# A change to a kernel

A Trainium2 kernel in Tile for eight cores. Each change is traced through the code before it is run; then its result is given, and at the end why.

## The inputs

From the reference program:

~~~python
kernel_name = 'mk_seq_preln_d1_jaxref_r8_ef38d2'
~~~

The reference program's inputs, by name, type and shape, before any split over the cores:

~~~text
L0_attn_x: bfloat16 [4, 512, 128]
L0_attn_Wq: bfloat16 [128, 1024]
L0_attn_Wk: bfloat16 [128, 1024]
L0_attn_Wv: bfloat16 [128, 1024]
L0_attn_Wr: bfloat16 [1024, 128]
L0_ffn_Wqkv: bfloat16 [6, 128, 3072]
L0_ffn_q_scale: bfloat16 [6, 64]
L0_ffn_k_scale: bfloat16 [6, 64]
L0_ffn_Wo: bfloat16 [6, 1024, 128]
L0_ffn_ln_g: bfloat16 [6, 128]
L0_ffn_ln_b: bfloat16 [6, 128]
L0_ffn_W1: bfloat16 [6, 128, 682]
L0_ffn_b1: bfloat16 [6, 682]
L0_ffn_W2: bfloat16 [6, 341, 128]
L0_ffn_b2: bfloat16 [6, 128]
~~~

## The kernel

This version passes the check below. Lines that stand in the diff are not repeated here, as marked.

~~~python
import numpy as np
import ml_dtypes
from concourse import mybir
import concourse.bass as bass
A = mybir.AluOpType
F = mybir.ActivationFunctionType
bf = mybir.dt.bfloat16
# ... lines 8 to 14 stand in the diff
def _consts():
    p = np.arange(128)
    d = p % 32
# ... lines 18 to 52 stand in the diff
    fl[:, 9] = 1e-5
    fl[:, 10] = 0.5 * LN40
    return big, offs, fl
def kernel(tc, ins, outs):
    nc = tc.nc
    out = outs[0]
    X = {k.replace("L0_", ""): v for k, v in ins.items()}
    big, offs, fl = _consts()
    cbig = nc.inline_tensor(big, name="cbig")
    cfl = nc.inline_tensor(fl, name="cfl")
    V, S, P, T = nc.vector, nc.scalar, nc.gpsimd, nc.tensor
    with (
        nc.allow_low_precision(reason="bf16 operands, fp32 accumulation"),
        nc.allow_non_contiguous_dma(reason="weights"),
        tc.tile_pool(name="w", bufs=1) as wp,
        tc.tile_pool(name="act", bufs=2) as ap,
        tc.tile_pool(name="one", bufs=1) as op,
        tc.tile_pool(name="mm", bufs=4, space=PS) as mp,
        tc.tile_pool(name="ss", bufs=2, space=PS) as sp,
    ):
        def mm(name="mm", dt=f32, w=512):
            return mp.tile([128, w], dt, name=name, tag="mm")
        xin = wp.tile([128, 4, 128], bf, name="xin")
        nc.sync.dma_start(out=xin[:], in_=X["attn_x"][0].rearrange("(t p) d -> p t d", p=128))
        cst = wp.tile([128, big.shape[1]], bf, name="cst")
        nc.scalar.dma_start(out=cst[:], in_=cbig[:, :])
        cf = wp.tile([128, 16], f32, name="cf")
        nc.sync.dma_start(out=cf[:], in_=cfl[:, :])
        wq = wp.tile([128, 3, 1024], bf, name="wq")
        for i, n in enumerate(("Wq", "Wk", "Wv")):
            nc.sync.dma_start(out=wq[:, i, :], in_=X["attn_" + n][:, :])
        wr = wp.tile([128, 8, 128], bf, name="wr")
        nc.sync.dma_start(out=wr[:], in_=X["attn_Wr"].rearrange("(b p) d -> p b d", p=128))
# ... lines 86 to 113 stand in the diff
            o, w = offs[n]
            return cst[:, o + lo : o + (w if hi is None else hi)]
        ident = C("id")
        pid = V.partition_id()
        par = V.snap(pid % 2)
        prev = V.snap((pid + 7) % 8)
        flag = wp.tile([128, 1], f32, name="flag")
        V.tensor_copy(out=flag[:], in_=cf[:, bass.ds(pid, 1)])
        nflag = wp.tile([128, 1], f32, name="nflag")
        V.tensor_scalar(out=nflag[:], in0=flag[:], scalar1=-1.0, scalar2=1.0, op0=A.mult, op1=A.add)
        obias = wp.tile([128, 1], f32, name="obias")
# ... lines 125 to 132 stand in the diff
        mv = op.tile([128, 4, 2], f32, name="mv")
        for t in range(4):
            V.bn_stats(out=st[:, t, :], in_=xin[:, t, :])
            V.bn_aggr(out=mv[:, t, :], in_=st[:, t, :])
        lnv = op.tile([128, 4], f32, name="lnv")
        S.activation(lnv[:], mv[:, :, 1], F.Ln, bias=eps)
        rst = op.tile([128, 4], f32, name="rst")
        S.activation(rst[:], lnv[:], F.Exp, scale=-0.5)
        xn = op.tile([128, 4, 128], bf, name="xn")
        for t in range(4):
            V.tensor_scalar(
                out=xn[:, t, :], in0=xin[:, t, :], scalar1=mv[:, t, 0:1], scalar2=rst[:, t : t + 1], op0=A.subtract, op1=A.mult
            )
        pt = mm("pt", bf)
        for t in range(4):
            T.transpose(pt[:, 128 * t : 128 * t + 128], xn[:, t, :], ident)
        xt = op.tile([128, 512], bf, name="xt")
        V.tensor_copy(out=xt[:, 0:256], in_=pt[:, bass.ds(par * 256, 256)])
        V.tensor_copy(out=xt[:, 256:512], in_=pt[:, bass.ds(256 - par * 256, 256)])
        pr = mm("pr", bf)
        for t in range(4):
            T.transpose(pr[:, 128 * t : 128 * t + 128], xin[:, t, :], ident)
        y = wp.tile([128, 256], f32, name="y")
# ... lines 156 to 175 stand in the diff
                    T.matmul(rb[:, 256 * j : 256 * j + 256], C(f"b{2 * hq + j}"), rz[:], start=True, stop=True)
                V.tensor_tensor(
                    out=on[:, 2 * hq : 2 * hq + 2, :],
                    in0=osb[:, 2 * hq : 2 * hq + 2, :],
                    in1=rb[:].rearrange("p (a b) -> p a b", a=2),
                    op=A.mult,
                )
# ... lines 183 to 189 stand in the diff
            if b % 2 == 1:
                V.tensor_copy(out=q1[:, b - 1 : b + 1, :], in_=pq[:].rearrange("p (a b) -> p a b", a=2))
        for kb in range(4):
# ... lines 193 to 199 stand in the diff
            for half in range(2):
                s = sp.tile([128, 2, 512], f32, name="s", tag="s")
                if half == 0:
                    for j in range(2):
                        T.matmul(s[:, j, :], ident, C("m1"), start=True, stop=False)
                for j in range(2):
                    r = slice(64 * j, 64 * j + 64)
# ... lines 207 to 219 stand in the diff
                po = mm("po")
            for kb in range(4):
# ... lines 222 to 228 stand in the diff
                        tile_position=(0, 64 * j),
                    )
            for kb in range(4):
                for j in range(2):
                    h = 2 * hp + j
                    c = h % 4
                    T.matmul(
                        zps[32 * c : 32 * c + 32, 0:256],
                        C(f"zi{h // 4}"),
                        pex[kb // 2][:, j, 256 * (kb % 2) : 256 * (kb % 2) + 256],
                        start=(h // 4 == 0 and kb == 0),
                        stop=(h // 4 == 3 and kb == 3),
                        tile_position=(0, 32 * c),
                    )
            if hp % 2 == 1:
                S.copy(out=osb[:, hp - 1 : hp + 1, :], in_=po[:].rearrange("p (a b) -> p a b", a=2))
        softmax_norm(zps[:, 0:256], 0)
        pw = mm("pw")
# ... lines 247 to 274 stand in the diff
        def exchange(src, n, nm):
            r = wp.tile([128, 8, n], bf, name=nm)
# ... lines 277 to 449 stand in the diff
        for t in range(2):
            T.transpose(pf[:, 128 * t : 128 * t + 128], fb[:, 128 * t : 128 * t + 128], ident)
        fo = op.tile([128, 256], bf, name="fo")
        V.tensor_copy(out=fo[:], in_=pf[:, 0:256])
        every = wp.tile([128, 8, 256], bf, name="every")
        with tc.collective(replica_groups=GROUPS, shared_outs=[every[:]], sems=1) as cc:
            cc.remote_dma_broadcast_einops(every[:], fo[:], remote_sem=cc.sems[0], repeat="R p f -> S p R f")
            cc.wait_inc(cc.sems[0], 16, acquire=[every[:]])
        nc.sync.dma_start(
            out=out[:, :, :].rearrange("a (h t p) d -> p a h t d", p=128, h=2),
            in_=every[:].rearrange("p (a h) (t d) -> p a h t d", h=2, t=2),
        )
~~~

## The check

Each version is built for the chip and then run in the instruction-level simulator with its race detector on. The run must end, and the outputs must be finite and agree with the reference within bounds. A version can fail by a data race, a semaphore race, a deadlock, NaN or inf, wrong values, a read of memory that it has not written, or a refusal by the build. The simulator fills memory that was never written with NaN and refuses most reads of bytes that still belong to an earlier tile. Tile gives a tile its slot at its first write; tiles of one tag take their slots in the order in which the code first writes them, while other ready work may be reordered; a deadlock over slots is found when the kernel is built. The race detector takes semaphore waits and drains, with what follows from them, as order. Queue order serves between TensorE's matmuls and transposes, except in the row-tile case below; on another engine it does not order a compute instruction's write after an earlier compute instruction's read, whatever the distance. It also counts as data races, when nothing orders them, two engines on one PSUM bank and 32-partition quadrant, reads included; two matmuls from different row tiles of one tiling mode into one bank and quadrant; and two Pool instructions in which different Q7 cores both read or both write the same 16 partitions, the cores being counted from each operand's start partition. A wait on an engine's compute instruction covers its earlier compute instructions. Most reads of SBUF or PSUM bytes last written under another tensor's name are refused, padding included.

## Change 1, to the kernel above

~~~diff
--- before.py
+++ after.py
@@ -8,7 +8,6 @@
 f32 = mybir.dt.float32
 PS = bass.MemoryType.PSUM
 GROUPS = [list(range(8))]
-QB = ((0, 96), (96, 96), (192, 64))
 LN40 = 40.0 * float(np.log(2.0))
 def input_shard_spec():
     return {"L0_attn_x": (("core_a", "core_b"), None, None)}
@@ -18,35 +17,31 @@
     t = np.arange(288) - 144.0
     ang = t[None, :] * (10000.0 ** (-d / 32.0))[:, None]
     z = ((2.0 * d + 25.6) / 89.6)[:, None] ** (t[None, :] / 16.0)
-    tabs = [np.cos(ang) * z, np.sin(ang) * z, np.cos(ang) / z, np.sin(ang) / z]
-    kr, qc = p[:, None], np.arange(96)[None, :]
+    items = [("cq", np.cos(ang) * z), ("sq", np.sin(ang) * z), ("ck", np.cos(ang) / z), ("sk", np.sin(ang) / z)]
+    kr, qc = p[:, None], np.arange(64)[None, :]
     m = np.where((qc <= kr) & (qc >= kr - 32), 0.0, -30000.0)
-    m4 = np.tile(m, (1, 4))
+    items.append(("m4", np.tile(m, (1, 8))))
     q = np.arange(256)[None, :]
-    m1 = np.concatenate([np.where(p[:, None] + 128 * kb > q, -400.0, 0.0) for kb in (0, 1)], 1)
-    ident = np.eye(128)
-    ones = np.full((128, 128), 1.0 / 128.0)
-    cols = [*tabs, m4, m1, ident, ones]
+    items.append(("m1", np.concatenate([np.where(p[:, None] + 128 * kb > q, -400.0, 0.0) for kb in (0, 1)], 1)))
+    items.append(("id", np.eye(128)))
+    items.append(("ones", np.full((128, 128), 1.0 / 128.0)))
+    items.append(("cen", np.eye(128) - 1.0 / 128.0))
+    items.append(("one1", np.ones((128, 128))))
     for g in range(4):
-        cols.append(np.tile(((np.arange(32) // 8) == g)[None, :], (128, 1)))
+        items.append((f"zi{g}", np.tile(((np.arange(32) // 8) == g)[None, :], (128, 1))))
     for g in range(4):
-        c = np.arange(64)[None, :] // 4
-        cols.append(c == 4 * g + p[:, None] // 32)
+        items.append((f"e{g}", (np.arange(64)[None, :] // 4) == 4 * g + p[:, None] // 32))
     for s in range(2):
         for g in range(4):
-            c = np.arange(128)[None, :] // 32
-            cols.append(p[:, None] == 64 * s + 4 * (4 * g + c))
+            items.append((f"r{s}{g}", p[:, None] == 64 * s + 4 * (4 * g + np.arange(128)[None, :] // 32)))
     for hp in range(8):
         h = 2 * hp + np.arange(128)[None, :] // 64
-        cols.append(p[:, None] == 32 * (h % 4) + 8 * (h // 4))
-    names = ["cq", "sq", "ck", "sk", "m4", "m1", "id", "ones"]
-    names += [f"zi{g}" for g in range(4)] + [f"e{g}" for g in range(4)]
-    names += [f"r{s}{g}" for s in range(2) for g in range(4)] + [f"b{hp}" for hp in range(8)]
+        items.append((f"b{hp}", p[:, None] == 32 * (h % 4) + 8 * (h // 4)))
     offs, o = {}, 0
-    for n, c in zip(names, cols):
+    for n, c in items:
         offs[n] = (o, c.shape[1])
         o += c.shape[1]
-    big = np.concatenate([np.asarray(c, np.float32) for c in cols], 1).astype(ml_dtypes.bfloat16)
+    big = np.concatenate([np.asarray(c, np.float32) for _, c in items], 1).astype(ml_dtypes.bfloat16)
     fl = np.zeros((128, 16), np.float32)
     fl[:, :8] = np.arange(8)[None, :] % 2
     fl[:, 8] = np.where(p < 32, -30000.0, 0.0)
@@ -86,28 +81,30 @@
         prm = wp.tile([128, 128], bf, name="prm")
         V.memset(prm[:], 0.0)
         rows = [("ffn_ln_g", 0, 128), ("ffn_ln_b", 0, 128), ("ffn_b2", 0, 128)]
-        rows += [("ffn_b1", o, n) for o, n in ((0, 128), (128, 128), (256, 85), (341, 128), (469, 128), (597, 85))]
         for i, (n, o, k) in enumerate(rows):
             nc.sync.dma_start(out=prm[6 * i : 6 * i + 6, :k], in_=X[n][:, o : o + k])
         for i, (n, o) in enumerate((("q", 0), ("q", 32), ("k", 0), ("k", 32))):
             for h in range(4):
                 nc.sync.dma_start(
-                    out=prm[54 + 6 * i : 60 + 6 * i, 32 * h : 32 * h + 32], in_=X[f"ffn_{n}_scale"][:, o : o + 32]
+                    out=prm[18 + 6 * i : 24 + 6 * i, 32 * h : 32 * h + 32], in_=X[f"ffn_{n}_scale"][:, o : o + 32]
                 )
         wv = [wp.tile([128, 1024], bf, name=f"wv{l}") for l in range(6)]
         wqk = [wp.tile([128, 8, 2, 128], bf, name=f"wqk{l}") for l in range(6)]
         wo = [wp.tile([128, 8, 128], bf, name=f"wo{l}") for l in range(6)]
-        w1 = [wp.tile([128, 682], bf, name=f"w1{l}") for l in range(6)]
+        w1 = [wp.tile([128, 2, 384], bf, name=f"w1{l}") for l in range(6)]
+        brow = [wp.tile([1, 768], bf, name=f"brow{l}") for l in range(6)]
         w2 = [wp.tile([128, 3, 128], bf, name=f"w2{l}") for l in range(6)]
         for l in range(6):
-            raw = ap.tile([128, 2048], bf, name="raw")
-            nc.sync.dma_start(out=raw[:], in_=X["ffn_Wqkv"][l][:, 0:2048])
             nc.sync.dma_start(out=wv[l][:], in_=X["ffn_Wqkv"][l][:, 2048:3072])
-            wsrc = raw[:].rearrange("p (g h a d) -> p g a h d", g=8, h=4, a=2)
-            for ab in range(2):
-                P.tensor_copy(out=wqk[l][:, :, ab, :].rearrange("p g (h d) -> p g h d", h=4), in_=wsrc[:, :, ab])
+            for wh in range(2):
+                raw = ap.tile([128, 1024], bf, name="raw")
+                nc.sync.dma_start(out=raw[:], in_=X["ffn_Wqkv"][l][:, 1024 * wh : 1024 * wh + 1024])
+                wsrc = raw[:].rearrange("p (g h a d) -> p g a h d", g=4, h=4, a=2)
+                for ab in range(2):
+                    P.tensor_copy(out=wqk[l][:, 4 * wh : 4 * wh + 4, ab, :].rearrange("p g (h d) -> p g h d", h=4), in_=wsrc[:, :, ab])
             nc.sync.dma_start(out=wo[l][:], in_=X["ffn_Wo"][l].rearrange("(b p) d -> p b d", p=128))
-            nc.sync.dma_start(out=w1[l][:], in_=X["ffn_W1"][l])
+            V.memset(w1[l][:, :, 341:384], 0.0)
+            nc.sync.dma_start(out=w1[l][:, :, 0:341], in_=X["ffn_W1"][l].rearrange("p (a f) -> p a f", a=2))
             nc.sync.dma_start(out=w2[l][:, :2, :], in_=X["ffn_W2"][l][0:256, :].rearrange("(b p) d -> p b d", p=128))
             nc.sync.dma_start(out=w2[l][0:85, 2, :], in_=X["ffn_W2"][l][256:341, :])
         def C(n, lo=0, hi=None):
@@ -125,8 +122,9 @@
         V.tensor_scalar(out=obias[:], in0=flag[:], scalar1=-1.0, scalar2=50.0, op0=A.add, op1=A.mult)
         hm = wp.tile([128, 1], f32, name="hm")
         V.tensor_tensor(out=hm[:], in0=nflag[:], in1=cf[:, 8:9], op=A.mult)
-        mask0 = wp.tile([128, 384], bf, name="mask0")
-        V.tensor_scalar(out=mask0[:], in0=C("m4"), scalar1=hm[:], scalar2=None, op0=A.add)
+        mask0 = wp.tile([128, 512], bf, name="mask0")
+        V.tensor_scalar(out=mask0[:, 0:256], in0=C("m4", 0, 256), scalar1=hm[:], scalar2=None, op0=A.add)
+        V.tensor_copy(out=mask0[:, 256:512], in_=C("m4", 256, 512))
         eps = cf[:, 9:10]
         hln40 = cf[:, 10:11]
         st = op.tile([128, 4, 6], f32, name="st")
@@ -156,20 +154,32 @@
         V.tensor_copy(out=y[:], in_=pr[:, bass.ds(par * 256, 256)])
         pp = mm("pp", bf)
         T.transpose(pp[:, 0:128], prm[:], ident)
-        par_t = wp.tile([128, 78], f32, name="par_t")
-        V.tensor_copy(out=par_t[:], in_=pp[:, 0:78])
+        par_t = wp.tile([128, 42], f32, name="par_t")
+        V.tensor_copy(out=par_t[:], in_=pp[:, 0:42])
+        lnb = wp.tile([128, 6], bf, name="lnb")
+        V.tensor_copy(out=lnb[:], in_=pp[:, 6:12])
+        b1r = wp.tile([1, 6, 768], bf, name="b1r")
+        V.memset(b1r[:], 0.0)
+        nc.sync.dma_start(
+            out=b1r[:].rearrange("p l (a f) -> p l a f", a=2)[:, :, :, 0:341],
+            in_=X["ffn_b1"][:, :].rearrange("l (a f) -> l a f", a=2).unsqueeze(0),
+        )
         def prmcol(i, l):
             return par_t[:, 6 * i + l : 6 * i + l + 1]
-        q1 = op.tile([128, 8, 256], bf, name="q1", tag="qs")
-        k1 = op.tile([128, 8, 512], bf, name="k1", tag="pt3")
-        v1 = op.tile([128, 4, 1024], bf, name="v1", tag="vt")
-        osb = op.tile([128, 8, 256], bf, name="osb")
-        on = op.tile([128, 8, 256], bf, name="on")
-        zall = wp.tile([128, 7, 256], f32, name="zall")
+        q1 = ap.tile([128, 8, 256], bf, name="q1", tag="qk")
+        k1 = [ap.tile([128, 4, 512], bf, name="k1", tag="ptl") for _ in range(2)]
+        v1 = [ap.tile([128, 2, 1024], bf, name="v1", tag="vt") for _ in range(2)]
+        osb = ap.tile([128, 8, 256], bf, name="osb", tag="sqt")
+        on = ap.tile([128, 8, 256], bf, name="on", tag="qk")
+        zall = wp.tile([128, 7, 256], bf, name="zall")
+        def zlog(ps, n, out_bf, stage, o):
+            zl = ap.tile([128, n], f32, name="zl", tag=f"zl{n}")
+            S.activation(zl[:], ps, F.Ln)
+            P.tensor_tensor(out=zall[:, stage, o : o + n], in0=zl[:], in1=zl[:], op=A.mult)
+            S.activation(out_bf, zl[:], F.Exp, scale=-1.0)
         def softmax_norm(zps, stage):
-            S.activation(zall[:, stage, :], zps, F.Ln)
             rz = ap.tile([128, 256], bf, name="rz")
-            S.activation(rz[:], zall[:, stage, :], F.Exp, scale=-1.0)
+            zlog(zps, 256, rz[:], 0, 0)
             for hq in range(4):
                 rb = mm("rb")
                 for j in range(2):
@@ -183,7 +193,7 @@
         for b in range(8):
             pk = mm("pk")
             T.matmul(pk[:], wq[:, 1, 128 * b : 128 * b + 128], xt[:], start=True, stop=True)
-            V.tensor_copy(out=k1[:, b, :], in_=pk[:])
+            V.tensor_copy(out=k1[b // 4][:, b % 4, :], in_=pk[:])
             if b % 2 == 0:
                 pq = mm("pq")
             T.matmul(pq[:, 256 * (b % 2) : 256 * (b % 2) + 256], wq[:, 0, 128 * b : 128 * b + 128], xt[:, 0:256], start=True, stop=True)
@@ -193,7 +203,7 @@
             for c in range(2):
                 pv = mm("pv")
                 T.matmul(pv[:], xt[:, 128 * kb : 128 * kb + 128], wq[:, 2, 512 * c : 512 * c + 512], start=True, stop=True)
-                V.tensor_copy(out=v1[:, kb, 512 * c : 512 * c + 512], in_=pv[:])
+                V.tensor_copy(out=v1[kb // 2][:, kb % 2, 512 * c : 512 * c + 512], in_=pv[:])
         zps = mm("zps")
         for hp in range(8):
             pex = []
@@ -207,13 +217,13 @@
                     for kb in range(2):
                         T.matmul(
                             s[:, j, 256 * kb : 256 * kb + 256],
-                            k1[r, hp, 256 * half + 128 * kb : 256 * half + 128 * kb + 128],
+                            k1[hp // 4][r, hp % 4, 256 * half + 128 * kb : 256 * half + 128 * kb + 128],
                             q1[r, hp, :],
                             start=(half == 1 and kb == 0),
                             stop=(kb == 1),
                             tile_position=(64 * j, 0),
                         )
-                pe = ap.tile([128, 2, 512], bf, name="pe", tag=("nn", "m1")[half])
+                pe = ap.tile([128, 2, 512], bf, name="pe", tag=("nn128", "m1128")[half])
                 S.activation(pe[:], s[:], F.Exp, scale=0.125, bias=obias[:] if half else 0.0)
                 pex.append(pe)
             if hp % 2 == 0:
@@ -222,7 +232,7 @@
                 for j in range(2):
                     T.matmul(
                         po[64 * j : 64 * j + 64, 256 * (hp % 2) : 256 * (hp % 2) + 256],
-                        v1[:, kb, 128 * hp + 64 * j : 128 * hp + 64 * j + 64],
+                        v1[kb // 2][:, kb % 2, 128 * hp + 64 * j : 128 * hp + 64 * j + 64],
                         pex[kb // 2][:, j, 256 * (kb % 2) : 256 * (kb % 2) + 256],
                         start=(kb == 0),
                         stop=(kb == 3),
@@ -247,28 +257,29 @@
         for b in range(8):
             T.matmul(pw[:, 0:256], wr[:, b, :], on[:, b, :], start=(b == 0), stop=(b == 7))
         V.tensor_tensor(out=y[:], in0=pw[:, 0:256], in1=y[:], op=A.add)
-        def ln_stats(src_bf):
+        def ln_feat(src_bf, n, gain, dst):
             pm = mm("pm")
-            T.matmul(pm[:, 0:256], C("ones"), src_bf, start=True, stop=True)
-            xc = ap.tile([128, 256], bf, name="xc")
-            V.tensor_tensor(out=xc[:], in0=src_bf, in1=pm[:, 0:256], op=A.subtract)
-            sq = ap.tile([128, 256], bf, name="sq")
-            V.tensor_tensor(out=sq[:], in0=xc[:], in1=xc[:], op=A.mult)
-            T.matmul(pm[:, 256:512], C("ones"), sq[:], start=True, stop=True)
-            lv = ap.tile([128, 256], f32, name="lv")
-            S.activation(lv[:], pm[:, 256:512], F.Ln, bias=eps)
-            rs = ap.tile([128, 256], f32, name="rs")
+            T.matmul(pm[:, 0:n], C("cen"), src_bf, start=True, stop=True)
+            sq = ap.tile([128, n], bf, name="sq")
+            S.activation(sq[:], pm[:, 0:n], F.Square)
+            pvr = mm("pvr")
+            T.matmul(pvr[:, 0:n], C("ones"), sq[:], start=True, stop=True)
+            lv = ap.tile([128, n], f32, name="lv")
+            S.activation(lv[:], pvr[:, 0:n], F.Ln, bias=eps)
+            rs = ap.tile([128, n], f32, name="rs")
             S.activation(rs[:], lv[:], F.Exp, scale=-0.5)
-            return xc, rs
+            if gain is None:
+                V.tensor_tensor(out=dst, in0=pm[:, 0:n], in1=rs[:], op=A.mult)
+            else:
+                V.scalar_tensor_tensor(out=dst, in0=pm[:, 0:n], scalar=gain, in1=rs[:], op0=A.mult, op1=A.mult)
         yb = op.tile([128, 256], bf, name="yb")
         V.tensor_copy(out=yb[:], in_=y[:])
-        xc, rs = ln_stats(yb[:])
         x = wp.tile([128, 256], f32, name="x")
-        xs1 = wp.tile([128, 288], bf, name="xs1")
-        xs2 = wp.tile([128, 256], bf, name="xs2")
-        V.tensor_tensor(out=x[:], in0=xc[:], in1=rs[:], op=A.mult)
-        V.tensor_copy(out=xs1[0:64, 32:288], in_=x[0:64, :])
-        V.tensor_copy(out=xs1[64:128, 33:288], in_=x[64:128, 0:255])
+        xs1 = [wp.tile([128, 288], bf, name=f"xs1{i}") for i in range(2)]
+        xs2 = [wp.tile([128, 256], bf, name=f"xs2{i}") for i in range(2)]
+        ln_feat(yb[:], 256, None, x[:])
+        V.tensor_copy(out=xs1[0][0:64, 32:288], in_=x[0:64, :])
+        V.tensor_copy(out=xs1[0][64:128, 33:288], in_=x[64:128, 0:255])
         snd = wp.tile([128, 34], bf, name="snd0")
         V.memset(snd[:, 33:34], 0.0)
         V.tensor_copy(out=snd[:, 0:33], in_=x[:, 223:256])
@@ -277,173 +288,219 @@
             with tc.collective(replica_groups=GROUPS, shared_outs=[r[:]], sems=1) as cc:
                 cc.remote_dma_broadcast_einops(r[:], src, remote_sem=cc.sems[0], repeat="R p f -> S p R f")
                 cc.wait_inc(cc.sems[0], 16, acquire=[r[:]])
-            return r
-        ssc = wp.tile([128, 288], f32, name="ssc")
-        V.memset(ssc[:], 1.0)
+            return r[:, bass.ds(prev, 1), :].rearrange("p a b -> p (a b)")
         for l in range(6):
-            tq = ap.tile([128, 4, 256], bf, name="tq")
-            tk = ap.tile([128, 4, 288], bf, name="tk")
-            nqB = ap.tile([128, 2], f32, name="nqB")
-            V.tensor_scalar(out=nqB[:, 0:1], in0=prmcol(10, l), scalar1=-1.0, scalar2=None, op0=A.mult)
-            V.tensor_scalar(out=nqB[:, 1:2], in0=prmcol(12, l), scalar1=-1.0, scalar2=None, op0=A.mult)
-            for t, cn, sn, lo, i, neg in ((tq, "cq", "sq", 32, 9, nqB[:, 0:1]), (tk, "ck", "sk", 0, 11, nqB[:, 1:2])):
-                V.tensor_scalar(out=t[:, 0, :], in0=C(cn, lo), scalar1=prmcol(i, l), scalar2=None, op0=A.mult)
-                V.tensor_scalar(out=t[:, 1, :], in0=C(cn, lo), scalar1=prmcol(i + 1, l), scalar2=None, op0=A.mult)
-                V.tensor_scalar(out=t[:, 2, :], in0=C(sn, lo), scalar1=neg, scalar2=None, op0=A.mult)
-                V.tensor_scalar(out=t[:, 3, :], in0=C(sn, lo), scalar1=prmcol(i, l), scalar2=None, op0=A.mult)
-            r1 = exchange(snd[:], 34, f"r1_{l}")
-            sel = r1[:, bass.ds(prev, 1), :].rearrange("p a b -> p (a b)")
-            V.tensor_scalar(out=xs1[0:64, 0:32], in0=sel[0:64, 1:33], scalar1=flag[0:64], scalar2=None, op0=A.mult)
-            V.tensor_scalar(out=xs1[64:128, 0:33], in0=sel[64:128, 0:33], scalar1=flag[64:128], scalar2=None, op0=A.mult)
-            def wblk(which, g, ab):
-                return wqk[l][:, 4 * which + g, ab, :]
-            qs = op.tile([128, 4, 2, 256], bf, name="qs")
-            ks = op.tile([128, 4, 2, 288], bf, name="ks")
-            q2 = op.tile([128, 4, 2, 256], bf, name="q2")
-            k2 = op.tile([128, 4, 2, 288], bf, name="k2")
+            pbr = mm("pbr")
+            for a in range(2):
+                T.matmul(pbr[0:1, 0:384], lnb[:, l : l + 1], w1[l][:, a, :], start=True, stop=True)
+                V.tensor_tensor(out=brow[l][:, 384 * a : 384 * a + 384], in0=pbr[0:1, 0:384], in1=b1r[:, l, 384 * a : 384 * a + 384], op=A.add)
+        ssc = [wp.tile([128, 160], f32, name=f"ssc{i}") for i in range(2)]
+        for t in ssc:
+            V.memset(t[:], 1.0)
+        def halo_in(l, sel):
+            xs = xs1[l % 2]
+            V.tensor_scalar(out=xs[0:64, 0:32], in0=sel[0:64, 1:33], scalar1=flag[0:64], scalar2=None, op0=A.mult)
+            V.tensor_scalar(out=xs[64:128, 0:33], in0=sel[64:128, 0:33], scalar1=flag[64:128], scalar2=None, op0=A.mult)
+        def front(l, c, kr):
+            xs = xs1[l % 2]
+            src = xs[:, 32 + 128 * c : 160 + 128 * c]
+            raw = ap.tile([128, 2, 2, 4, 128], bf, name="qk")
+            sqt = ap.tile([128, 2, 2, 4, 128], bf, name="sqt")
+            halo = c == 0
+            for wh in range(2):
+                for ab in range(2):
+                    pb = mm("pb")
+                    for g in range(4):
+                        T.matmul(pb[:, 128 * g : 128 * g + 128], wqk[l][:, 4 * wh + g, ab, :], src, start=True, stop=True)
+                    S.copy(out=raw[:, wh, ab].rearrange("p g t -> p (g t)"), in_=pb[:])
+                    S.activation(sqt[:, wh, ab].rearrange("p g t -> p (g t)"), pb[:], F.Square)
+            if halo:
+                rawh = ap.tile([128, 2, 4, 32], bf, name="rawh")
+                sqh = ap.tile([128, 2, 4, 32], bf, name="sqh")
+                ph = mm("ph")
+                for ab in range(2):
+                    for g in range(4):
+                        o = 128 * ab + 32 * g
+                        T.matmul(ph[:, o : o + 32], wqk[l][:, 4 + g, ab, :], xs[:, 0:32], start=True, stop=True)
+                S.copy(out=rawh[:].rearrange("p a g t -> p (a g t)"), in_=ph[:, 0:256])
+                S.activation(sqh[:].rearrange("p a g t -> p (a g t)"), ph[:, 0:256], F.Square)
             pss = mm("pss")
             for g in range(4):
-                for wh, dst, sqd in ((0, qs, q2), (1, ks, k2)):
-                    pb = mm("pb")
+                for ab in range(2):
+                    for wh in range(2):
+                        T.matmul(pss[64 * wh : 64 * wh + 64, 0:128], C(f"e{g}"), sqt[:, wh, ab, g], start=(g + ab == 0), stop=(g + ab == 4), tile_position=(0, 64 * wh))
+            w = 160 if halo else 128
+            if halo:
+                for g in range(4):
                     for ab in range(2):
-                        T.matmul(pb[:, 256 * ab : 256 * ab + 256], wblk(wh, g, ab), xs1[:, 32:288], start=True, stop=True)
-                    lo = 32 * wh
-                    pv3 = pb[:].rearrange("p (a t) -> p a t", a=2)
-                    S.activation(sqd[:, g, :, lo:], pv3, F.Square)
-                    S.copy(out=dst[:, g, :, lo:], in_=pv3)
-            ph = mm("ph")
-            for g in range(4):
+                        T.matmul(pss[64:128, 128:160], C(f"e{g}"), sqh[:, ab, g], start=(g + ab == 0), stop=(g + ab == 4), tile_position=(0, 64))
+                V.tensor_scalar(out=ssc[c][64:128, 128:160], in0=pss[64:128, 128:160], scalar1=1e-24, scalar2=None, op0=A.max)
+            V.tensor_scalar(out=ssc[c][:, 0:128], in0=pss[:, 0:128], scalar1=1e-24, scalar2=None, op0=A.max)
+            rl = ap.tile([128, 160], f32, name="rl")
+            S.activation(rl[:, 0:w], ssc[c][:, 0:w], F.Ln, scale=float(2.0**40))
+            rn = ap.tile([128, 160], bf, name="rn")
+            S.activation(rn[:, 0:w], rl[:, 0:w], F.Exp, scale=-0.5, bias=hln40)
+            qr = ap.tile([128, 2, 4, 128], bf, name="qr")
+            def rotate(srcs, pn, wh, n, col, dst):
+                sfx = f"{n}"
+                nn = ap.tile([128, 2, 4, n], bf, name="nn", tag="nn" + sfx)
                 for ab in range(2):
-                    T.matmul(ph[:, 64 * g + 32 * ab : 64 * g + 32 * ab + 32], wblk(1, g, ab), xs1[:, 0:32], start=True, stop=True)
-            ph4 = ph[:, 0:256].rearrange("p (g a t) -> p g a t", g=4, a=2)
-            S.activation(k2[:, :, :, 0:32], ph4, F.Square)
-            S.copy(out=ks[:, :, :, 0:32], in_=ph4)
-            for g in range(4):
-                for ab in range(2):
-                    T.matmul(pss[0:64, 0:256], C(f"e{g}"), q2[:, g, ab, :], start=(g + ab == 0), stop=(g + ab == 4), tile_position=(0, 0))
-                    T.matmul(pss[64:128, 0:288], C(f"e{g}"), k2[:, g, ab, :], start=(g + ab == 0), stop=(g + ab == 4), tile_position=(0, 64))
-            V.tensor_scalar(out=ssc[0:64, 0:256], in0=pss[0:64, 0:256], scalar1=1e-24, scalar2=None, op0=A.max)
-            V.tensor_scalar(out=ssc[64:128, :], in0=pss[64:128, 0:288], scalar1=1e-24, scalar2=None, op0=A.max)
-            rl = ap.tile([128, 288], f32, name="rl")
-            S.activation(rl[:], ssc[:], F.Ln, scale=float(2.0**40))
-            rn = ap.tile([128, 288], bf, name="rn")
-            S.activation(rn[:], rl[:], F.Exp, scale=-0.5, bias=hln40)
-            vt = op.tile([128, 3, 1024], bf, name="vt")
-            for b, (q0, nq) in enumerate(QB):
-                nk = nq + 32
-                for c in range(2):
+                    V.scalar_tensor_tensor(
+                        out=nn[:, ab].rearrange("p g t -> p (g t)"),
+                        in0=srcs[:, ab].rearrange("p g t -> p (g t)"),
+                        scalar=prmcol(3 + 2 * wh + ab, l),
+                        in1=pn,
+                        op0=A.mult,
+                        op1=A.mult,
+                    )
+                ta = C("qk"[wh] == "q" and "cq" or "ck", col, col + n)
+                tb = C("qk"[wh] == "q" and "sq" or "sk", col, col + n)
+                m1 = ap.tile([128, 2, 4, n], bf, name="m1", tag="m1" + sfx)
+                m2 = ap.tile([128, 2, 4, n], bf, name="m2", tag="m2" + sfx)
+                nf = nn[:].rearrange("p a g t -> p (a g) t")
+                V.tensor_tensor(out=m2[:].rearrange("p a g t -> p (a g) t"), in0=nf, in1=tb.unsqueeze(1).to_broadcast([128, 8, n]), op=A.mult)
+                V.tensor_tensor(out=m1[:].rearrange("p a g t -> p (a g) t"), in0=nf, in1=ta.unsqueeze(1).to_broadcast([128, 8, n]), op=A.mult)
+                P.tensor_tensor(out=dst(0), in0=m1[:, 0], in1=m2[:, 1], op=A.subtract)
+                P.tensor_tensor(out=dst(1), in0=m1[:, 1], in1=m2[:, 0], op=A.add)
+            for wh in range(2):
+                pn = mm("pn")
+                for g in range(4):
+                    T.matmul(pn[:, 128 * g : 128 * g + 128], C(f"r{wh}{g}"), rn[:, 0:128], start=True, stop=True)
+                dst = (lambda ab: qr[:, ab]) if wh == 0 else (lambda ab: kr[:, ab, :, 32 + 128 * c : 160 + 128 * c])
+                rotate(raw[:, wh], pn[:], wh, 128, 32 + 128 * c, dst)
+            if halo:
+                pnh = mm("pnh")
+                for g in range(4):
+                    T.matmul(pnh[:, 32 * g : 32 * g + 32], C(f"r1{g}"), rn[:, 128:160], start=True, stop=True)
+                rotate(rawh, pnh[:, 0:128], 1, 32, 0, lambda ab: kr[:, ab, :, 0:32])
+            return qr
+        def values(l, c):
+            vt = ap.tile([128, 2, 1024], bf, name="vt", tag="vt")
+            for b in range(2):
+                o = 128 * c + 64 * b
+                for h in range(2):
                     pv = mm("pv")
-                    T.matmul(pv[0:nk, :], xs1[:, q0 : q0 + nk], wv[l][:, 512 * c : 512 * c + 512], start=True, stop=True)
-                    V.tensor_copy(out=vt[0:nk, b, 512 * c : 512 * c + 512], in_=pv[0:nk, :])
-            qr = op.tile([128, 4, 2, 256], bf, name="qr")
-            kr = op.tile([128, 4, 2, 288], bf, name="kr")
-            for u in range(2):
-                for wh, src, dst, tb, n in ((0, qs, qr, tq, 256), (1, ks, kr, tk, 288)):
-                    nn = ap.tile([128, 2, 2, n], bf, name="nn", tag="nn")
-                    for gg in range(2):
-                        g = 2 * u + gg
-                        pn = mm("pn")
-                        T.matmul(pn[:, 0:n], C(f"r{wh}{g}"), rn[:, 0:n], start=True, stop=True)
-                        V.tensor_tensor(
-                            out=nn[:, gg], in0=src[:, g], in1=pn[:, 0:n].unsqueeze(1).to_broadcast([128, 2, n]), op=A.mult
-                        )
-                    m1 = ap.tile([128, 2, 2, n], bf, name="m1", tag="m1")
-                    m2 = ap.tile([128, 2, 2, n], bf, name="m2", tag="m2")
-                    for ab in range(2):
-                        V.tensor_tensor(out=m1[:, :, ab], in0=nn[:, :, ab], in1=tb[:, ab, :].unsqueeze(1).to_broadcast([128, 2, n]), op=A.mult)
-                        V.tensor_tensor(out=m2[:, :, ab], in0=nn[:, :, 1 - ab], in1=tb[:, 2 + ab, :].unsqueeze(1).to_broadcast([128, 2, n]), op=A.mult)
-                    P.tensor_tensor(out=dst[:, 2 * u : 2 * u + 2], in0=m1[:], in1=m2[:], op=A.add)
-            pt3 = op.tile([128, 3, 4, 384], bf, name="pt3")
-            for b, (q0, nq) in enumerate(QB):
-                nk = nq + 32
-                for hh in range(2):
-                    s = sp.tile([128, 2, 512], f32, name="s", tag="s")
-                    for j in range(2):
-                        mk = (mask0[:] if b == 0 else C("m4")).rearrange("p (g q) -> p g q", g=4)[0:nk, :, 0:nq]
-                        T.matmul(s[0:nk, j, 0 : 4 * nq].rearrange("p (g q) -> p g q", g=4), ident[0:nk, 0:nk], mk, start=True, stop=False)
+                    T.matmul(pv[0:96, :], xs1[l % 2][:, o : o + 96], wv[l][:, 512 * h : 512 * h + 512], start=True, stop=True)
+                    V.tensor_copy(out=vt[0:96, b, 512 * h : 512 * h + 512], in_=pv[0:96, :])
+            return vt
+        def attend(l, c, qr, kr, vt):
+            pt = ap.tile([128, 4, 2, 4, 64], bf, name="pt", tag="ptl")
+            mk = mask0 if c == 0 else C("m4")
+            for hh in range(2):
+                s = sp.tile([128, 2, 512], f32, name="s", tag="s")
+                for j in range(2):
+                    T.matmul(s[0:96, j, :], ident[0:96, 0:96], mk[0:96, :], start=True, stop=False)
+                for b in range(2):
                     for g in range(4):
                         for ab in range(2):
                             for j in range(2):
                                 h = 2 * hh + j
                                 r = slice(32 * h, 32 * h + 32)
+                                ko = 128 * c + 64 * b
                                 T.matmul(
-                                    s[0:nk, j, nq * g : nq * g + nq],
-                                    kr[r, g, ab, q0 : q0 + nk],
-                                    qr[r, g, ab, q0 : q0 + nq],
+                                    s[0:96, j, 256 * b + 64 * g : 256 * b + 64 * g + 64],
+                                    kr[r, ab, g, ko : ko + 96],
+                                    qr[r, ab, g, 64 * b : 64 * b + 64],
                                     start=False,
-                                    stop=(g == 3 and ab == 1),
+                                    stop=(b == 1 and g == 3 and ab == 1),
                                     tile_position=(32 * h, 0),
                                 )
-                    S.activation(pt3[0:nk, b, 2 * hh : 2 * hh + 2, 0 : 4 * nq], s[0:nk, :, 0 : 4 * nq], F.Exp, scale=8.0)
+                S.activation(pt[0:96, 2 * hh : 2 * hh + 2].rearrange("p h b g q -> p h (b g q)"), s[0:96], F.Exp, scale=8.0)
             zps = mm("zps")
-            for b, (q0, nq) in enumerate(QB):
-                nk = nq + 32
+            for b in range(2):
                 for g in range(4):
                     for h in range(4):
-                        T.matmul(
-                            zps[32 * h : 32 * h + 32, q0 : q0 + nq],
-                            C(f"zi{g}")[0:nk],
-                            pt3[0:nk, b, h, nq * g : nq * g + nq],
-                            start=(g == 0),
-                            stop=(g == 3),
-                            tile_position=(0, 32 * h),
-                        )
-            for hq in range(4):
+                        T.matmul(zps[32 * h : 32 * h + 32, 64 * b : 64 * b + 64], C(f"zi{g}")[0:96], pt[0:96, h, b, g], start=(g == 0), stop=(g == 3), tile_position=(0, 32 * h))
+            rz = ap.tile([128, 128], bf, name="rz1")
+            zlog(zps[:, 0:128], 128, rz[:], 1 + l, 128 * c)
+            ob = ap.tile([128, 8, 128], bf, name="ob")
+            on = ap.tile([128, 8, 128], bf, name="on1")
+            pw = mm("pw")
+            for hq in range(2):
                 po = mm("po")
-                for i in range(2):
-                    hp = 2 * hq + i
-                    for b, (q0, nq) in enumerate(QB):
-                        nk = nq + 32
+                for i in range(4):
+                    hp = 4 * hq + i
+                    for b in range(2):
                         for j in range(2):
                             h = 2 * hp + j
                             T.matmul(
-                                po[64 * j : 64 * j + 64, 256 * i + q0 : 256 * i + q0 + nq],
-                                vt[0:nk, b, 64 * h : 64 * h + 64],
-                                pt3[0:nk, b, h % 4, nq * (h // 4) : nq * (h // 4) + nq],
+                                po[64 * j : 64 * j + 64, 128 * i + 64 * b : 128 * i + 64 * b + 64],
+                                vt[0:96, b, 64 * h : 64 * h + 64],
+                                pt[0:96, h % 4, b, h // 4],
                                 start=True,
                                 stop=True,
                                 tile_position=(0, 64 * j),
                             )
-                S.copy(out=osb[:, 2 * hq : 2 * hq + 2, :], in_=po[:].rearrange("p (a b) -> p a b", a=2))
-            softmax_norm(zps[:, 0:256], 1 + l)
-            pw = mm("pw")
-            for b in range(8):
-                T.matmul(pw[:, 0:256], wo[l][:, b, :], on[:, b, :], start=(b == 0), stop=(b == 7))
-            snd2 = wp.tile([128, 2], bf, name=f"snd2_{l}")
-            V.tensor_tensor(out=snd2[:], in0=pw[:, 254:256], in1=x[:, 254:256], op=A.add)
-            V.tensor_tensor(out=xs2[0:64, :], in0=pw[0:64, 0:256], in1=x[0:64, :], op=A.add)
-            V.tensor_tensor(out=xs2[64:128, 1:256], in0=pw[64:128, 0:255], in1=x[64:128, 0:255], op=A.add)
-            V.tensor_tensor(out=x[:], in0=pw[:, 0:256], in1=x[:], op=A.add)
-            r2 = exchange(snd2[:], 2, f"r2_{l}")
-            sel2 = r2[:, bass.ds(prev, 1), :].rearrange("p a b -> p (a b)")
-            V.tensor_scalar(out=xs2[64:128, 0:1], in0=sel2[64:128, 1:2], scalar1=flag[64:128], scalar2=None, op0=A.mult)
-            xc, rs = ln_stats(xs2[:])
-            xg = ap.tile([128, 256], bf, name="xg")
-            V.scalar_tensor_tensor(out=xg[:], in0=xc[:], scalar=prmcol(0, l), in1=rs[:], op0=A.mult, op1=A.mult)
-            xf = ap.tile([128, 256], bf, name="xf")
-            V.tensor_scalar(out=xf[:], in0=xg[:], scalar1=prmcol(1, l), scalar2=None, op0=A.add)
-            gl = ap.tile([128, 3, 256], bf, name="gl")
-            hd = ap.tile([128, 3, 256], bf, name="hd")
-            NB = (128, 128, 85)
-            for i in range(3):
-                pg = mm("pg")
-                n = NB[i]
-                T.matmul(pg[0:n, 0:256], w1[l][:, 341 + 128 * i : 341 + 128 * i + n], xf[:], start=True, stop=True)
-                T.matmul(pg[0:n, 256:512], w1[l][:, 128 * i : 128 * i + n], xf[:], start=True, stop=True)
-                S.activation(gl[0:n, i, :], pg[0:n, 0:256], F.Gelu, bias=prmcol(6 + i, l)[0:n])
-                V.scalar_tensor_tensor(out=hd[0:n, i, :], in0=pg[0:n, 256:512], scalar=prmcol(3 + i, l)[0:n], in1=gl[0:n, i, :], op0=A.add, op1=A.mult)
+                o2 = ob[:, 4 * hq : 4 * hq + 4].rearrange("p a t -> p (a t)")
+                S.copy(out=o2, in_=po[:])
+                rb = mm("rb")
+                for i in range(4):
+                    T.matmul(rb[:, 128 * i : 128 * i + 128], C(f"b{4 * hq + i}"), rz[:], start=True, stop=True)
+                V.tensor_tensor(out=on[:, 4 * hq : 4 * hq + 4].rearrange("p a t -> p (a t)"), in0=o2, in1=rb[:], op=A.mult)
+                for i in range(4):
+                    hp = 4 * hq + i
+                    T.matmul(pw[:, 0:128], wo[l][:, hp, :], on[:, hp, :], start=(hp == 0), stop=(hp == 7))
+            t0 = 128 * c
+            snd2 = None
+            if c == 1:
+                snd2 = wp.tile([128, 2], bf, name=f"snd2_{l}")
+                V.tensor_tensor(out=snd2[:], in0=pw[:, 126:128], in1=x[:, 254:256], op=A.add)
+            e = 1 if c == 0 else 0
+            xx = xs2[l % 2]
+            V.tensor_tensor(out=xx[0:64, t0 : t0 + 128], in0=pw[0:64, 0:128], in1=x[0:64, t0 : t0 + 128], op=A.add)
+            V.tensor_tensor(out=xx[64:128, t0 + 1 : t0 + 128 + e], in0=pw[64:128, 0 : 127 + e], in1=x[64:128, t0 : t0 + 127 + e], op=A.add)
+            V.tensor_tensor(out=x[:, t0 : t0 + 128], in0=pw[:, 0:128], in1=x[:, t0 : t0 + 128], op=A.add)
+            return snd2
+        def ffn(l, c):
+            t0 = 128 * c
+            xf = ap.tile([128, 128], bf, name="xf")
+            ln_feat(xs2[l % 2][:, t0 : t0 + 128], 128, prmcol(0, l), xf[:])
+            gl = ap.tile([128, 384], bf, name="gl")
+            hd = ap.tile([128, 384], bf, name="hd")
+            pga = [None, None]
+            for a in (1, 0):
+                pg = pga[a] = mm("pg")
+                for i in range(3):
+                    o = pg[:, 128 * i : 128 * i + 128]
+                    T.matmul(o, w1[l][:, a, 128 * i : 128 * i + 128], xf[:], start=True, stop=False)
+                    T.matmul(o, brow[l][:, 384 * a + 128 * i : 384 * a + 128 * i + 128], C("one1")[0:1, :], start=False, stop=True)
+                if a == 1:
+                    S.activation(gl[:], pg[:, 0:384], F.Gelu)
+            V.tensor_tensor(out=hd[:], in0=pga[0][:, 0:384], in1=gl[:], op=A.mult)
             p2 = mm("p2")
             for i in range(3):
-                n = NB[i]
-                T.matmul(p2[:, 0:256], w2[l][0:n, i, :], hd[0:n, i, :], start=(i == 0), stop=(i == 2))
+                n = (128, 128, 85)[i]
+                T.matmul(p2[:, 0:128], w2[l][0:n, i, :], hd[0:n, 128 * i : 128 * i + 128], start=(i == 0), stop=(i == 2))
             b2 = prmcol(2, l)
+            snd = None
+            def res(dst, pr, o, n):
+                V.scalar_tensor_tensor(out=dst, in0=p2[pr, o : o + n], scalar=b2[pr], in1=x[pr, t0 + o : t0 + o + n], op0=A.add, op1=A.add)
+            al, lo, hi = slice(0, 128), slice(0, 64), slice(64, 128)
             if l < 5:
-                snd = wp.tile([128, 34], bf, name=f"snd{l + 1}")
-                V.memset(snd[:, 33:34], 0.0)
-                V.scalar_tensor_tensor(out=snd[:, 0:33], in0=p2[:, 223:256], scalar=b2, in1=x[:, 223:256], op0=A.add, op1=A.add)
-                V.scalar_tensor_tensor(out=xs1[0:64, 32:288], in0=p2[0:64, 0:256], scalar=b2[0:64], in1=x[0:64, :], op0=A.add, op1=A.add)
-                V.scalar_tensor_tensor(out=xs1[64:128, 33:288], in0=p2[64:128, 0:255], scalar=b2[64:128], in1=x[64:128, 0:255], op0=A.add, op1=A.add)
-            V.scalar_tensor_tensor(out=x[:], in0=p2[:, 0:256], scalar=b2, in1=x[:], op0=A.add, op1=A.add)
+                if c == 1:
+                    snd = wp.tile([128, 34], bf, name=f"snd{l + 1}")
+                    V.memset(snd[:, 33:34], 0.0)
+                    res(snd[:, 0:33], al, 95, 33)
+                e = 1 if c == 0 else 0
+                xx = xs1[(l + 1) % 2]
+                res(xx[0:64, 32 + t0 : 160 + t0], lo, 0, 128)
+                res(xx[64:128, 33 + t0 : 160 + t0 + e], hi, 0, 127 + e)
+            res(x[:, t0 : t0 + 128], al, 0, 128)
+            return snd
+        for l in range(6):
+            sel = exchange(snd[:], 34, f"r1_{l}")
+            kr = ap.tile([128, 2, 4, 288], bf, name="kr", tag="krl")
+            halo_in(l, sel)
+            q_0 = front(l, 0, kr)
+            v_0 = values(l, 0)
+            attend(l, 0, q_0, kr, v_0)
+            q_1 = front(l, 1, kr)
+            v_1 = values(l, 1)
+            snd2 = attend(l, 1, q_1, kr, v_1)
+            sel2 = exchange(snd2[:], 2, f"r2_{l}")
+            V.tensor_scalar(out=xs2[l % 2][64:128, 0:1], in0=sel2[64:128, 1:2], scalar1=flag[64:128], scalar2=None, op0=A.mult)
+            ffn(l, 0)
+            snd = ffn(l, 1)
         fb = op.tile([128, 256], bf, name="fb")
         V.tensor_tensor(out=fb[:], in0=x[:], in1=y[:], op=A.add)
         pf = mm("pf", bf)
~~~

### Trace

1. Hunks in order.
 - Constants: `QB` goes; `m4` becomes 8×64 columns; `cen` and `one1` are added.
 - Weights: `prm` loses the b1 rows. `raw` is halved, `w1` is padded to [2,384], and `brow` (6×[1,768]) is new.
 - `mask0` grows to 512 columns.
 - Parameters: `par_t` shrinks; `lnb` and `b1r` ([1,6,768]) are new.
 - Tags: `q1`, `k1`, `v1`, `osb`, `on` move from `op` (bufs 1) to `ap` (bufs 2), under `qk`, `ptl`, `vt`, `sqt`. `zall` becomes bf16, with `zlog` on Pool.
 - `ln_stats` becomes `ln_feat`; `xs1` and `xs2` are doubled.
 - The layer body is split into `front`, `values`, `attend`, `ffn` over two halves of 128 tokens.

2. Masks. `m4` has column 64(4b+g)+q. Scores go to `256 * b + 64 * g`, the same order. `mask0[:, 0:256]` adds `hm` to block b=0 only, the only block of half 0 whose first 32 keys are the halo. Columns 256:512 are copied. This closes.

3. FFN bias. `prm` rows 6..11 are `ffn_ln_b`, so `pp[:,6:12]` is ln_b by feature. `brow` = ln_b·W1 + b1, which replaces adding ln_b before W1. Pads: `V.memset(w1[l][:, :, 341:384], 0.0)` and `V.memset(b1r[:], 0.0)` write what the DMAs leave. In `ffn`, each i issues a start matmul and then the K=1 accumulate before the next i starts. The Trainium skill's PSUM page says a start clears the bank's bits but not its data, so finished columns survive. Half a=1 takes Gelu and a=0 multiplies it, as before. Scale columns: rows 18..41 give `prmcol(3 + 2 * wh + ab)`. This closes.

4. Coverage of `xs1`, where unwritten bytes would be NaN. Lower rows: 32:160 at c=0, 160:288 at c=1, halo 0:32. Upper rows: c=0 gives 33:161 from 128 values, c=1 gives 161:288 from 127, halo 0:33. `xs2` upper rows: 1:129, 129:256, and column 0 from `sel2`. All columns are written before `front`, `values` or `ffn` reads them. `snd2` is formed from `x[:, 254:256]` before x is updated, and `snd` takes `p2` 95:128 with x 223:256. No hole.

5. `front`. For c=0, `pss[64:128,128:160]` starts after the main groups have stopped, so clearing bits harms nothing. `ssc[0][0:64,128:160]` keeps 1.0 from the memset, so `rn[:,0:160]` is finite. For c=1, `w` is 128. Rotation: dst(0)=A·n0·cos−B·n1·sin and dst(1)=B·n1·cos+A·n0·sin, as the removed `tq`/`tk` gave. Key tables start at column 32+128c, the halo's at 0. Pool operands all start at partition 0, so each core keeps its own partitions. One PSUM input per Vector instruction holds throughout.

6. `attend`. Half 0 reads `kr` columns 0:96 and 64:160; half 1 reads 128:224 and 192:288. `front(l,1)` writes 160:288, after half 0's range. Row tile h=2hh+j goes to bank j of a fresh `s`, so each bank sees one 32-row tile besides the identity matmul. `zps` uses four column tiles in separate quadrants. `po` columns 128i+64b cover all 512. Only partitions 0:96 of `pt` and `vt` are written and read. This closes.

7. PSUM slots. `mm` has 4 banks, and `s` has 2 slots of 2 banks: 8 in all. In `attend` at most `zps`, `po`, `rb`, `pw` are held; in `ffn`, `pm`/`pvr` and later `pg`,`pg`,`p2`. First writes follow code order: `pw` is first written after the first `rb`. For `qk`: q1, on, raw, raw; each older one is released by then. `ptl`: two k1 tiles, then pt. No cycle of slots.

8. SBUF space: does it fit? Many tiles moved from one buffer to two, so it is summed per partition, padded to 32 bytes. Tags default to the given name; otherwise the six `w1{l}` would share one slot.
 - wp, first part: xin 1024; cst 5120 columns = 10240 (1152+512+512+4·128+128+256+1024+1024); cf 64; wq 6144; wr 2048; prm 256; wv 12288; wqk 24576; wo 12288; w1 9216; brow 9216; w2 4608. Sum 91968.
 - wp, rest: four scalars 128; mask0 1024; y 1024; par_t 192; lnb 32; b1r 9216; zall 3584; x 1024; xs1 1152; xs2 1024; six snd 576; ssc 1280; r1 3264; snd2 and r2 384; every 4096. Sum 28000. wp = 119968.
 - op: st 96; mv, lnv, rst 96; xn 1024; xt 1024; yb, fb, fo 1536. op = 3776.

9. ap, one buffer each: raw 2048; qk, ptl, vt, sqt 16384; zl256 1024; rz 512; nn128, m1128, m2128 6144; the three 32-wide ones 1536; sq, lv, rs 2560; rawh, sqh 1024; rl 640; rn 320; qr 2048; rz1 256; zl128 512; ob, on1 4096; xf 256; gl, hd 1536; krl 4608. Sum 45504; two buffers 91008. Total 119968+3776+91008 = 214752.

10. The limit. The Trainium skill's SBUF page gives 224 KiB active on trn2, less 16 KiB of descriptor scratch: about 208 KiB, or 212992 bytes. The total exceeds it by 1760.

11. Test of the method on the passing code.
 - wp: 102016.
 - op: 55488, including qs 4096, ks 4608, q2 4096, k2 4608, pt3 9216, vt 8192, osb, on and qr 4096 each, and kr 4608.
 - ap: 24800 doubled, 49600.
 - Total 207104, which fits 212992 with 5888 left. The change adds 7648 net, more than was left. The [1,N] tiles `brow` and `b1r`, 18432 bytes together, are charged on every partition although one uses them. No pool closes before the end, so no bytes return.

12. Other doubts. `zall` is written and never read in the printed lines, which harms no value. The 4-D DMA into `b1r` has matching shapes [1,6,2,341] and a contiguous last dim. The lines not shown alter no allocation in the diff.

13. Weighing. Dataflow, masks, accumulation groups and slot order all close. The one finding is the space sum, certain on every schedule if usable space is 212992 bytes; the margin of 1760 is small and that limit is stated as approximate. The forecast is that the build refuses the kernel for lack of SBUF space, before any run.

Verdict before the run: the build refuses it (chance of passing: 24 in 100).

### Result

The version was refused by the build.

~~~text
ValueError: Not enough space for pool "one" with 3.6875 kb per partition, max_allocated=0 in MemoryType.SB. There was 1.8125 kb per partition left
Pool allocated at kernel.py:71
~~~

## Trying a fix

Steps 8 to 11 found this fault. The message gives pool "one" 3.6875 kb (3776 bytes, step 8's `op`) against 1.8125 kb (1856) left: 1920 short. A repair must free that. `b1r` and `brow` take 9216 each, and the sum can overwrite `b1r`, whose old values nothing else reads.

~~~diff
--- before.py
+++ after.py
@@ -93,5 +93,4 @@
         wo = [wp.tile([128, 8, 128], bf, name=f"wo{l}") for l in range(6)]
         w1 = [wp.tile([128, 2, 384], bf, name=f"w1{l}") for l in range(6)]
-        brow = [wp.tile([1, 768], bf, name=f"brow{l}") for l in range(6)]
         w2 = [wp.tile([128, 3, 128], bf, name=f"w2{l}") for l in range(6)]
         for l in range(6):
@@ -294,5 +293,5 @@
             for a in range(2):
                 T.matmul(pbr[0:1, 0:384], lnb[:, l : l + 1], w1[l][:, a, :], start=True, stop=True)
-                V.tensor_tensor(out=brow[l][:, 384 * a : 384 * a + 384], in0=pbr[0:1, 0:384], in1=b1r[:, l, 384 * a : 384 * a + 384], op=A.add)
+                V.tensor_tensor(out=b1r[:, l, 384 * a : 384 * a + 384], in0=pbr[0:1, 0:384], in1=b1r[:, l, 384 * a : 384 * a + 384], op=A.add)
         ssc = [wp.tile([128, 160], f32, name=f"ssc{i}") for i in range(2)]
         for t in ssc:
@@ -464,5 +463,5 @@
                     o = pg[:, 128 * i : 128 * i + 128]
                     T.matmul(o, w1[l][:, a, 128 * i : 128 * i + 128], xf[:], start=True, stop=False)
-                    T.matmul(o, brow[l][:, 384 * a + 128 * i : 384 * a + 128 * i + 128], C("one1")[0:1, :], start=False, stop=True)
+                    T.matmul(o, b1r[:, l, 384 * a + 128 * i : 384 * a + 128 * i + 128], C("one1")[0:1, :], start=False, stop=True)
                 if a == 1:
                     S.activation(gl[:], pg[:, 0:384], F.Gelu)
~~~

Dropping `brow` frees 9216 bytes, so 11072 stand before pool "one", which needs 3776; 7296 stay spare. The add reads and writes the same elements in step, as the update of `x` does, and the zero pads stay zero. All six layers' bias rows now share one tile, each layer on columns of its own. The remaining risk is a fault the refusal hid: a start flag clearing an open group in `pss`, a slot cycle, or bf16 error. Chance of passing: 72 in 100.

The patched version passed the check.

The run confirms that removing `brow` makes room for pool "one", and that none of the hidden faults the forecast named fails the check; the patched version was not run on a chip. The patch cures the fault for the check. It gives up the separate `brow` tiles, so all six layers' bias rows share `b1r`, but keeps the folded bias. Staging `raw` under another `act` tag of equal size would free 4096 bytes, also more than the 1920 that are short.

## Why change 1 failed

The rule is in the code and the message: a pool charges each tag once per buffer, a [1,N] tile is charged on every partition, and the slots of all open pools together must fit one partition.

Before the change the sums came to 207104, which fits. The pools of the moved tiles do not grow in sum, though a tag in `act` counts twice: `act` and `one` together fall from 105088 to 94784. `w` grows from 102016 to 119968, and `brow` with `b1r` is 18432 of what the change adds to it.

On a chip. The build refuses this version, so no program exists and nothing reaches a chip.

The trace in hindsight. The forecast before the first run was right, and steps 8 to 10 decided it. The sums `w` 119968, `act` 91008 and `one` 3776 hold. With them the message implies a limit of 212832 bytes, 160 under the Trainium skill's approximate 208 KiB; no printed line accounts for those 160.

The 1760 of steps 10 and 13 and the 5888 of step 11 are right against the 212992 that those steps take. Against the implied limit the shortfall is 1920, and 5728 remained before the change.

Step 1 is wrong in "with `zlog` on Pool": only the product into `zall` is issued on `P`, while the Ln and Exp are issued on `S`. The forecast does not rest on it.

The refusal did not test the dataflow, slot-order and accumulation findings of steps 2 to 7. The patched version passed with that code unchanged apart from where the bias rows are stored, which agrees with those findings.

To carry over. When a change adds or widens tiles, [1,N] rows included, or moves them to other tags or to a pool with more buffers, add up the largest tile of each tag times its buffers, padded, over all open pools. Treat a total within a few hundred bytes of 208 KiB as undecided, because the approximate limit was 160 bytes too generous here.
